# A change to a kernel

A Trainium2 kernel in raw Bass. Each change is traced through the code before it is run; then its result is given, and at the end why.

## The inputs

From the reference program:

~~~python
kernel_name = 'mk_lm_tower_d1_tok_ids1024_r4_de65ca'
~~~

The reference program's inputs, by name, type and shape:

~~~text
x: int32 [128, 128]
L0_tok_weight: float32 [32000, 256]
L0_attn_W_qkv: float32 [256, 768]
L0_attn_qn_w: float32 [256]
L0_attn_kn_w: float32 [256]
L0_attn_W_out: float32 [256, 256]
L0_attn_b_out: float32 [256]
L0_ffn_w_gate: int32 [768, 256]
L0_ffn_w_up: int32 [768, 256]
L0_ffn_w_down: int32 [256, 768]
~~~

## The kernel

This version passes the check below. Parts that the changes do not touch are left out, as marked.

~~~python
from contextlib import ExitStack
import concourse.bass as bass
from concourse import mybir
ALU = mybir.AluOpType
ACT = mybir.ActivationFunctionType
F32 = mybir.dt.float32
F16 = mybir.dt.float16
BF16 = mybir.dt.bfloat16
I32 = mybir.dt.int32
U32 = mybir.dt.uint32
AX_X = mybir.AxisListType.X
P = 128
TILES = 2
BLOCK = 32
HEAD = 16
W_SCALE = 32.0
MAX_VAL = 448.0
MIN_POW = 2.0 ** -6
TO_ULP = 1.5 * 2.0 ** 20
EXPONENT = 0x7F800000
INT8 = 127.0
EPS_LN = 1e-5
EPS_RMS = 1e-6
EPS_DEN = 1e-6
class Group:
    def __init__(self, pair, offset):
        self.pair, self.offset = pair, offset
    def plus(self, n):
        return Group(self.pair, self.offset + n)
    @property
    def slot(self):
        return self.offset % 2
    @property
    def first(self):
        return isinstance(self.pair, int) and self.offset == 0
    def past(self, n):
        return not isinstance(self.pair, int) or self.offset >= n
    def count(self, per, done=0):
        return self.pair * (2 * per) + (self.offset * per + done)
    def slot_count(self, per, done=0):
        return self.pair * per + (self.offset // 2 * per + done)
def lm_tower(nc, tokens, table, w_qkv, qn_w, kn_w, norm_cols, w_out, b_out, w_gate, w_up, w_down, out):
    N, B = tokens.shape
    VOCAB, D = table.shape
    HID = w_gate.shape[1]
    NG = B // TILES
    C = D // P
    J = HID // P
    NB = TILES * D // BLOCK
    HC = P // HEAD
    TOK = TILES * P
    HB = 3
    KVW = P + HC
    assert J % HB == 0 and N == P and D == 256 and TILES == 2 and B % TILES == 0 and HID % P == 0
    ctx = ExitStack()
    with ctx:
        def sb(name, shape, dt):
            return ctx.enter_context(nc.sbuf_tensor(name, shape, dt))
        def ps(name, shape):
            return ctx.enter_context(nc.psum_tensor(name, shape, F32))
        def sem(name):
            return ctx.enter_context(nc.semaphore(name))
# ... lines 63 to 81 left out
        ones_col = sb("ones_col", [P, 1], F32)
# ... lines 83 to 104 left out
        xn = sb("xn", [P, TILES * D], F32)
        x_parts = sb("x_parts", [P, 2, C, TILES, P], F16)
# ... lines 107 to 113 left out
        q_sq = sb("q_sq", [P, C, TOK], F32)
        q_sum = sb("q_sum", [P, TOK], F32)
        q_var = sb("q_var", [P, TILES], F32)
        q_eps = sb("q_eps", [P, TILES], F32)
        kv = sb("kv", [P, TILES, C, KVW], F32)
        den = sb("den", [P, TILES, C, HC], F32)
        rec = sb("rec", [P, TILES, C, HC], F32)
        on = sb("on", [P, TILES, D], F32)
        o_parts = sb("o_parts", [P, 2, C, TILES, P], F16)
# ... lines 123 to 128 left out
        yn = sb("yn", [P, TILES * D], F32)
        y_parts = sb("y_parts", [P, 2, C, TILES, P], F16)
# ... lines 131 to 137 left out
        ps_q = ps("ps_q", [P, 2 * D])
        ps_p = ps("ps_p", [P, 2 * D])
# ... lines 140 to 143 left out
        ps_o = [ps_s, ps_k[1]]
# ... lines 145 to 150 left out
        SET_POOL = 8
# ... lines 152 to 179 left out
        xh_done = sem("xh_done")
        xl_done = sem("xl_done")
# ... lines 182 to 188 left out
        qr_done = sem("qr_done")
        qsq_done = sem("qsq_done")
        qsum_done = sem("qsum_done")
        qss_done = sem("qss_done")
        qvar_done = sem("qvar_done")
        qeps_done = sem("qeps_done")
        kvps_done = sem("kvps_done")
        kv_done = sem("kv_done")
        o_done = sem("o_done")
        den_done = sem("den_done")
        rec_done = sem("rec_done")
        on_done = sem("on_done")
        ot_landed = sem("ot_landed")
        oh_done = sem("oh_done")
        ol_done = sem("ol_done")
        proj_done = sem("proj_done")
        h1_done = sem("h1_done")
# ... lines 206 to 209 left out
        yn_done = sem("yn_done")
        yt_landed = sem("yt_landed")
        yh_done = sem("yh_done")
        yl_done = sem("yl_done")
# ... lines 214 to 218 left out
        down_done = sem("down_done")
        res_done = sem("res_done")
        stored = [sem(f"stored_{s}") for s in range(2)]
        out_v = out.rearrange("(g t p) d -> g p t d", t=TILES, p=P)
        def parts(ap):
            v = ap.rearrange("p (n c t) e -> p n c (t e)", n=2, c=C)
            return v[:, 0], v[:, 1]
        def by_chunk(ap):
            return ap.rearrange("p (t c e) -> p c t e", t=TILES, c=C)
        blocks = lambda ap: ap.rearrange("p (b e) -> p b e", e=BLOCK)
        def spread(ap):
            return ap.unsqueeze(2).to_broadcast([P, NB, BLOCK])
        FIRST_LOOP, LAST_LOOP = 3, NG - 5
        PAIRS = (LAST_LOOP - FIRST_LOOP + 1) // 2
        def run(eng, step):
            for g in range(-4, FIRST_LOOP):
                step(Group(0, g), True, g + 3 >= 0, g + 2 >= 0, g + 1 >= 0, g >= 0, g >= 1)
            with eng.Fori(0, PAIRS) as pair:
                for o in range(2):
                    step(Group(pair, FIRST_LOOP + o), True, True, True, True, True, True)
            for g in range(FIRST_LOOP + 2 * PAIRS, NG + 1):
                step(Group(0, g), g + 4 < NG, g + 3 < NG, g + 2 < NG, g + 1 < NG, g < NG, True)
        block = ctx.enter_context(nc.Block())
        @block.sync
        def _(sp):
            sp.dma_start(idx_all[:, :], tokens).then_inc(idx_landed, 16)
            sp.dma_start(norm_row[:, 0, :], qn_w.partition_broadcast(P)).then_inc(small_landed, 16)
            sp.dma_start(norm_row[:, 1, :], kn_w.partition_broadcast(P)).then_inc(small_landed, 16)
            sp.dma_start(norm_col[:, :, :], norm_cols).then_inc(small_landed, 16)
            sp.dma_start(bias_row[:, :], b_out.partition_broadcast(P)).then_inc(small_landed, 16)
            sp.dma_start(wqkv_f[:, :, :], w_qkv.rearrange("(c p) n -> p c n", p=P)).then_inc(wqkv_landed, 16)
            for t in range(TILES):
                sp.wait_ge(rows_landed[0][t], 16)
            sp.dma_start(wout_f[:, :, :], w_out.rearrange("(c p) n -> p c n", p=P)).then_inc(wout_landed, 16)
            sp.dma_start(gate_i[:, :, :], w_gate.rearrange("(c p) n -> p c n", p=P)).then_inc(ffn_landed, 16)
            sp.dma_start(up_i[:, :, :], w_up.rearrange("(c p) n -> p c n", p=P)).then_inc(ffn_landed, 16)
            sp.dma_start(down_i[:, :, :], w_down.rearrange("(j p) n -> p j n", p=P)).then_inc(ffn_landed, 16)
            def transpose(dst, src, landed):
                sp.sem_inc(transposing, 1)
                sp.dma_start_transpose(dst[:, :, :], src[:, :, :, :, :].rearrange("p n c t e -> p (n c t e)")
                                       ).then_inc(landed, 16)
            def step(g, load, quant, norm, attn, ffn, tail):
                q, a, f, b = g.plus(2), g.plus(1), g, g.plus(-1)
                if ffn:
                    sp.wait_ge(yl_done, f.count(1, 1))
                    transpose(y_t, y_parts, yt_landed)
                if norm:
                    sp.wait_ge(xl_done, q.count(1, 1))
                    transpose(x_t, x_parts, xt_landed)
                if attn:
                    sp.wait_ge(ol_done, a.count(1, 1))
                    transpose(o_t, o_parts, ot_landed)
                if tail:
                    sp.wait_ge(res_done, b.count(1, 1))
                    row = b.count(1)
                    src = result[:, b.slot, :].rearrange("p (t d) -> p t d", t=TILES)
                    if isinstance(row, int):
                        dst = out_v[row]
                    else:
                        dst = out_v[bass.ds(row, 1)].rearrange("g p t d -> (g p) t d")
                    sp.dma_start(dst, src).then_inc(stored[b.slot], 16)
            run(sp, step)
            for s in range(2):
                sp.wait_ge(stored[s], 16 * (NG // 2))
        @block.gpsimd
        def _(pool):
            pool.memset(heads[:, :, :], 1.0).then_inc(set_pool, 1)
            pool.memset(ones_col[:, :], 1.0).then_inc(set_pool, 1)
            pool.memset(minus_half[:, :], -0.5).then_inc(set_pool, 1)
            pool.memset(plus_half[:, :], 0.5).then_inc(set_pool, 1)
            pool.memset(eps_ln[:, :], EPS_LN).then_inc(set_pool, 1)
            pool.memset(eps_k[:, :], EPS_RMS * W_SCALE ** 2).then_inc(set_pool, 1)
            pool.wait_ge(set_pool, 6)
            pool.affine_select(out=heads[:, :, :], in_=heads[:, :, :], compare_op=ALU.is_ge, fill=0.0,
                               base=0, pattern=[[-HEAD, HC], [0, HEAD]], channel_multiplier=1).then_inc(set_pool, 1)
            pool.wait_ge(set_pool, 7)
            pool.affine_select(out=heads[:, :, :], in_=heads[:, :, :], compare_op=ALU.is_ge, fill=0.0,
                               base=HEAD - 1, pattern=[[HEAD, HC], [0, HEAD]], channel_multiplier=-1).then_inc(set_pool, 1)
            pool.wait_ge(idx_landed, 16)
            def step(g, load, quant, norm, attn, ffn, tail):
                m, n, q, a, f, b = g.plus(4), g.plus(3), g.plus(2), g.plus(1), g, g.plus(-1)
                def low_part(fg, j):
                    pool.wait_ge(hh_done, fg.count(J, j + 1))
                    pool.tensor_tensor(hid_l[:, j, :], hid[:, j % HB, :], hid_h[:, j, :],
                                       ALU.subtract).then_inc(hl_done, 1)
                def gather(t):
                    pool.indirect_dma_start(
                        raw[:, m.slot, t * D:(t + 1) * D], None, table,
                        bass.IndirectOffsetOnAxis(ap=idx_now[:, m.slot, t:t + 1].bitcast(U32), axis=0),
                    ).then_inc(rows_landed[m.slot][t], 16)
                if norm:
                    pool.wait_ge(grid_done, q.count(1, 1))
                    if q.past(2):
                        pool.wait_ge(h1_done, q.count(1, -1))
                    pool.tensor_tensor(blocks(h0[:, q.slot, :]), blocks(grid[:, :]), spread(scale[:, :]),
                                       ALU.mult).then_inc(h0_done, 1)
                if load:
                    cols = m.count(TILES)
# ... lines 317 to 320 left out
                    for t in range(TILES):
                        if m.past(2):
                            pool.wait_ge(rows_landed[m.slot][t], m.slot_count(16))
                    pool.tensor_copy(idx_now[:, m.slot, :], src).then_inc(idx_staged, 1)
                if ffn:
                    pool.wait_ge(mv2_done, f.count(TILES, TILES))
# ... lines 327 to 372 left out
                if quant:
                    pool.wait_ge(magic_done, n.count(1, 1))
                    pool.tensor_tensor(shifted[:, :], xs[:, :], magic[:, :], ALU.add).then_inc(shifted_done, 1)
                if ffn:
                    low_part(f, 2)
                    low_part(f, 3)
                if quant:
                    pool.wait_ge(shifted_done, n.count(1, 1))
                    if n.past(1):
                        pool.wait_ge(h0_done, n.count(1))
                    pool.tensor_tensor(grid[:, :], shifted[:, :], magic[:, :], ALU.subtract).then_inc(grid_done, 1)
                if ffn:
                    low_part(f, 4)
            run(pool, step)
        @block.scalar
        def _(act):
            for c in range(C):
                act.wait_ge(wqkv_scaled, 2 * c + 2)
                act.activation(wqkv_h[:, c, :], wqkv_f[:, c, :], ACT.Copy).then_inc(wqkv_high, 1)
            act.wait_ge(wout_landed, 16)
            act.activation(wout_h[:, :, :], wout_f[:, :, :], ACT.Copy, scale=W_SCALE).then_inc(wout_high, 1)
            def step(g, load, quant, norm, attn, ffn, tail):
                q, a, f, b = g.plus(2), g.plus(1), g, g.plus(-1)
                def k_square(t):
                    act.wait_ge(kvp_done, a.count(TILES, t + 1))
                    act.activation(sq_junk[:, t, :], ps_k[t][:, 0:D], ACT.Square, scale=D ** -0.5,
                                   accum_out=k_ssq[:, t:t + 1]).then_inc(ssq_done, 1)
                def k_relu_tile(t):
                    if a.past(1):
                        act.wait_ge(kvps_done, a.count(TILES, t + 1 - TILES))
                    act.activation(k_relu[:, t, :], ps_k[t][:, 0:D], ACT.Relu).then_inc(kr_done, 1)
                def v_tile(t):
                    act.wait_ge(beta_done, a.count(1, 1))
                    act.activation(v_aug[:, t, :, 0:P], ps_k[t][:, D:2 * D].rearrange("p (c e) -> p c e", c=C),
                                   ACT.Copy, scale=v_aug[:, t, 0, P:P + 1]).then_inc(v_done, 1)
                def hidden(j):
                    act.wait_ge(gu_done, f.count(J, j + 1))
                    if f.past(1) or j >= 2:
                        act.wait_ge(hid_done, f.count(J, j + 1 - 2))
                    act.activation(sg[:, j % 2, :], ps_g[j % 2][:, 0, :], ACT.Silu,
                                   scale=1.0 / INT8).then_inc(sg_done, 1)
                def high_part(fg, j):
                    act.wait_ge(hid_done, fg.count(J, j + 1))
                    if fg.past(1):
                        act.wait_ge(down_done, fg.count(J, j + 1 - J))
                    act.activation(hid_h[:, j, :], hid[:, j % HB, :], ACT.Copy).then_inc(hh_done, 1)
                if attn:
                    k_square(0)
                if tail:
                    high_part(b, 5)
                if attn:
                    k_relu_tile(0)
                    k_square(1)
                    k_relu_tile(1)
                if ffn:
                    act.wait_ge(yn_done, f.count(TILES, TILES))
                    if f.past(1):
                        act.wait_ge(yt_landed, f.count(16))
                        act.wait_ge(gu_done, f.count(J))
                    act.activation(y_parts[:, 0], by_chunk(yn[:, :]), ACT.Copy).then_inc(yh_done, 1)
                if attn:
                    act.wait_ge(q_done, a.count(1, 1))
                    if a.past(1):
                        act.wait_ge(o_done, a.count(TILES))
                    act.activation(q_relu[:, :, :], ps_q[:, :].rearrange("p (c n) -> p c n", c=C),
                                   ACT.Relu).then_inc(qr_done, 1)
                    v_tile(0)
                    v_tile(1)
                    if a.past(1):
                        act.wait_ge(qsum_done, a.count(1))
                    act.activation(q_sq[:, :, :], ps_q[:, :].rearrange("p (c n) -> p c n", c=C),
                                   ACT.Square).then_inc(qsq_done, 1)
                    if a.first:
                        act.wait_ge(ffn_landed, 48)
                        act.activation(gate_w[:, :, :], gate_i[:, :, :], ACT.Copy).then_inc(ffn_w_ready, 1)
                        act.activation(up_w[:, :, :], up_i[:, :, :], ACT.Copy).then_inc(ffn_w_ready, 1)
                        act.activation(down_w[:, :, :], down_i[:, :, :], ACT.Copy).then_inc(ffn_w_ready, 1)
                if norm:
                    act.wait_ge(xn_done, q.count(TILES, TILES))
                    if q.past(1):
                        act.wait_ge(xt_landed, q.count(16))
                        act.wait_ge(q_done, q.count(1))
                    act.activation(x_parts[:, 0], by_chunk(xn[:, :]), ACT.Copy).then_inc(xh_done, 1)
                if ffn:
                    hidden(0)
                if attn:
                    act.wait_ge(on_done, a.count(TILES, TILES))
                    if a.past(1):
                        act.wait_ge(ot_landed, a.count(16))
                        act.wait_ge(proj_done, a.count(1))
                    act.activation(o_parts[:, 0], by_chunk(on[:, :, :].rearrange("p t d -> p (t d)")),
                                   ACT.Copy).then_inc(oh_done, 1)
                if ffn:
                    high_part(f, 0)
                    hidden(1)
                    high_part(f, 1)
                    hidden(2)
                    hidden(3)
                    high_part(f, 2)
                    hidden(4)
                    high_part(f, 3)
# ... lines 474 to 477 left out
        def _(dve):
            done = [0]
            def chain(ins):
                done[0] += 1
                ins.then_inc(set_dve, 1)
                dve.wait_ge(set_dve, done[0])
# ... lines 484 to 489 left out
            def scale_wqkv(c):
                dve.wait_ge(wqkv_landed, 16)
                dve.tensor_tensor(wqkv_f[:, c, 0:2 * D], wqkv_f[:, c, 0:2 * D],
                                  sign_row[:, :, :].rearrange("p a d -> p (a d)"), ALU.mult).then_inc(wqkv_scaled, 1)
                dve.tensor_scalar(wqkv_f[:, c, 2 * D:3 * D], wqkv_f[:, c, 2 * D:3 * D], W_SCALE, None,
                                  ALU.mult).then_inc(wqkv_scaled, 1)
            def low_weights():
                for c in range(C):
                    dve.wait_ge(wqkv_high, c + 1)
                    dve.tensor_tensor(wqkv_l[:, c, :], wqkv_f[:, c, :], wqkv_h[:, c, :],
                                      ALU.subtract).then_inc(wqkv_low, 1)
                dve.wait_ge(wout_high, 1)
                dve.scalar_tensor_tensor(wout_l[:, :, :], wout_f[:, :, :], W_SCALE, wout_h[:, :, :],
                                         ALU.mult, ALU.subtract).then_inc(wout_low, 1)
            def masks():
                dve.wait_ge(set_pool, SET_POOL)
                for c in range(C):
                    dve.tensor_scalar(kv_mask[:, c, :], heads[:, :, :].rearrange("p h e -> p (h e)"),
                                      norm_abs[:, c:c + 1], None, ALU.mult).then_inc(masks_ready, 1)
                    dve.tensor_scalar(sum_mask[:, c, :], heads[:, :, 0], norm_abs[:, c:c + 1], None,
                                      ALU.mult).then_inc(masks_ready, 1)
            def step(g, load, quant, norm, attn, ffn, tail):
                n, q, a, f, b = g.plus(3), g.plus(2), g.plus(1), g, g.plus(-1)
                def hidden(fg, j):
                    dve.wait_ge(sg_done, fg.count(J, j + 1))
                    if fg.past(1) or j >= HB:
                        dve.wait_ge(hl_done, fg.count(J, j + 1 - HB))
                    dve.scalar_tensor_tensor(hid[:, j % HB, :], ps_g[j % 2][:, 1, :], 0.5 / INT8, sg[:, j % 2, :],
                                             ALU.mult, ALU.mult).then_inc(hid_done, 1)
                def kv_out(t):
                    if a.first and t == 0:
                        dve.wait_ge(masks_ready, 2 * C)
                    dve.wait_ge(kvps_done, a.count(TILES, t + 1))
                    if a.past(1):
                        dve.wait_ge(o_done, a.count(TILES, t + 1 - TILES))
                    src = ps_kv[t][:, 0:C * (P + 1)].rearrange("p (c e) -> p c e", c=C)
                    dve.tensor_tensor(kv[:, t, :, 0:P], src[:, :, 0:P], kv_mask[:, :, :], ALU.mult).then_inc(kv_done, 1)
                    dve.tensor_tensor(kv[:, t, :, P:KVW], src[:, :, P:P + 1].to_broadcast([P, C, HC]),
                                      sum_mask[:, :, :], ALU.mult).then_inc(kv_done, 1)
                def normalise():
                    dve.wait_ge(qeps_done, a.count(1, 1))
                    for t in range(TILES):
                        dve.wait_ge(o_done, a.count(TILES, t + 1))
                        src = ps_o[t][:, 0:C * KVW].rearrange("p (c e) -> p c e", c=C)
                        dve.tensor_scalar(den[:, t, :, :], src[:, :, P:KVW], q_eps[:, t:t + 1], None,
                                          ALU.add).then_inc(den_done, 1)
                    for t in range(TILES):
                        dve.wait_ge(den_done, a.count(TILES, t + 1))
                        dve.reciprocal(rec[:, t, :, :], den[:, t, :, :]).then_inc(rec_done, 1)
                    if a.past(1):
                        dve.wait_ge(ol_done, a.count(1))
                    for t in range(TILES):
                        dve.wait_ge(rec_done, a.count(TILES, t + 1))
                        src = ps_o[t][:, 0:C * KVW].rearrange("p (c e) -> p c e", c=C)
                        dve.tensor_tensor(on[:, t, :].rearrange("p (c h e) -> p c h e", c=C, h=HC),
                                          src[:, :, 0:P].rearrange("p c (h e) -> p c h e", h=HC),
                                          rec[:, t, :, :].unsqueeze(3).to_broadcast([P, C, HC, HEAD]),
                                          ALU.mult).then_inc(on_done, 1)
                if ffn:
                    dve.wait_ge(proj_done, f.count(1, 1))
                    dve.wait_ge(bias_done, f.count(1, 1))
                    dve.scalar_tensor_tensor(h1[:, f.slot, :], ps_p[:, :], W_SCALE ** -2, h0[:, f.slot, :],
                                             ALU.mult, ALU.add).then_inc(h1_done, 1)
                    dve.wait_ge(h1_done, f.count(1, 1))
                    for t in range(TILES):
                        dve.bn_stats(stats2[:, t, :], h1[:, f.slot, t * D:(t + 1) * D]).then_inc(stats2_done, 1)
                    if f.past(1):
# ... lines 557 to 567 left out
                    dve.wait_ge(stats1_done, q.count(TILES, TILES))
                    dve.sem_inc(seen, 1)
                    for t in range(TILES):
                        dve.bn_aggr(mv1[:, t, :], stats1[:, t, :]).then_inc(mv1_done, 1)
                    if q.first:
                        masks()
                if ffn:
                    dve.wait_ge(rstd2_done, f.count(1, 1))
                    if f.past(1):
                        dve.wait_ge(yh_done, f.count(1))
                        dve.wait_ge(yl_done, f.count(1))
                    for t in range(TILES):
                        dve.tensor_scalar(yn[:, t * D:(t + 1) * D], h1[:, f.slot, t * D:(t + 1) * D],
                                          mv2[:, t, 0:1], rstd2[:, t:t + 1], ALU.subtract,
                                          ALU.mult).then_inc(yn_done, 1)
                    dve.wait_ge(yh_done, f.count(1, 1))
                    dve.tensor_tensor(y_parts[:, 1], by_chunk(yn[:, :]), y_parts[:, 0], ALU.subtract).then_inc(yl_done, 1)
                if norm:
                    dve.wait_ge(rstd1_done, q.count(1, 1))
                    if q.past(1):
                        dve.wait_ge(xh_done, q.count(1))
                        dve.wait_ge(xl_done, q.count(1))
                    for t in range(TILES):
                        dve.tensor_scalar(xn[:, t * D:(t + 1) * D], h0[:, q.slot, t * D:(t + 1) * D],
                                          mv1[:, t, 0:1], rstd1[:, t:t + 1], ALU.subtract,
                                          ALU.mult).then_inc(xn_done, 1)
                if attn:
                    kv_out(0)
                    kv_out(1)
                    dve.wait_ge(qsq_done, a.count(1, 1))
                    if a.past(1):
                        dve.wait_ge(qss_done, a.count(1))
                    dve.tensor_tensor(q_sum[:, :], q_sq[:, 0, :], q_sq[:, 1, :], ALU.add).then_inc(qsum_done, 1)
                if norm:
                    dve.wait_ge(xh_done, q.count(1, 1))
                    dve.tensor_tensor(x_parts[:, 1], by_chunk(xn[:, :]), x_parts[:, 0], ALU.subtract).then_inc(xl_done, 1)
                if attn:
                    dve.wait_ge(qss_done, a.count(1, 1))
                    dve.tensor_scalar(q_var[:, :], ps_q[:, 0:TILES], EPS_DEN ** 2 / D,
                                      EPS_DEN ** 2 * EPS_RMS * W_SCALE ** 2, ALU.mult, ALU.add).then_inc(qvar_done, 1)
                if quant:
                    for t in range(TILES):
                        dve.wait_ge(rows_landed[n.slot][t], n.slot_count(16, 16))
                    dve.tensor_reduce(amax[:, :], blocks(raw[:, n.slot, :]), AX_X, ALU.max,
                                      apply_absolute_value=True).then_inc(amax_done, 1)
                if attn:
                    normalise()
                if ffn:
                    hidden(f, 0)
                if quant:
                    dve.wait_ge(amax_done, n.count(1, 1))
                    if n.past(1):
                        dve.wait_ge(h0_done, n.count(1))
                    dve.tensor_scalar(scale[:, :], amax[:, :], 1.0 / MAX_VAL, 2.0 ** -126, ALU.mult,
                                      ALU.max).then_inc(scale_done, 1)
                    dve.wait_ge(scale_done, n.count(1, 1))
                    if n.past(1):
                        dve.wait_ge(xs_done, n.count(1))
                    dve.reciprocal(inv_scale[:, :], scale[:, :]).then_inc(inv_done, 1)
                    if n.first:
                        scale_wqkv(0)
                if attn:
                    dve.wait_ge(oh_done, a.count(1, 1))
                    dve.tensor_tensor(o_parts[:, 1], by_chunk(on[:, :, :].rearrange("p t d -> p (t d)")),
                                      o_parts[:, 0], ALU.subtract).then_inc(ol_done, 1)
                if ffn:
                    hidden(f, 1)
                if quant:
                    dve.wait_ge(xs_done, n.count(1, 1))
                    dve.tensor_scalar(pow2[:, :].bitcast(I32), xs[:, :].bitcast(I32), EXPONENT, None,
                                      ALU.bitwise_and).then_inc(pow2_done, 1)
                    dve.wait_ge(pow2_done, n.count(1, 1))
                    if n.past(1):
                        dve.wait_ge(grid_done, n.count(1))
                    dve.tensor_scalar(magic[:, :], pow2[:, :], MIN_POW, TO_ULP, ALU.max, ALU.mult).then_inc(magic_done, 1)
                    if n.first:
                        scale_wqkv(1)
# ... lines 645 to 647 left out
                if tail:
# ... lines 649 to 651 left out
                    dve.scalar_tensor_tensor(result[:, b.slot, :], ps_d[:, :, :].rearrange("p t d -> p (t d)"),
                                             2.0 / INT8, h1[:, b.slot, :], ALU.mult, ALU.add).then_inc(res_done, 1)
                if ffn:
                    hidden(f, 3)
                if attn:
                    dve.wait_ge(xn_done, a.count(TILES, TILES))
                    rows = h0[:, a.slot, :].rearrange("p (t d) -> p t d", t=TILES)
                    dve.tensor_tensor(rows, rows, bias_row[:, :].unsqueeze(1).to_broadcast([P, TILES, D]),
                                      ALU.add).then_inc(bias_done, 1)
                if ffn:
                    hidden(f, 4)
            run(dve, step)
        @block.tensor
        def _(pe):
            pe.wait_ge(set_pool, SET_POOL)
            def high_products(dst, x, w_h, w_l):
                for c in range(C):
                    pe.matmul(dst, *order(x, w_h, c), start=(c == 0), stop=False)
                    pe.matmul(dst, *order(x, w_l, c), start=False, stop=False)
            def low_products(dst, x, w_h):
                for c in range(C):
                    last = pe.matmul(dst, *order(x, w_h, c), start=False, stop=(c == C - 1))
                return last
            def order(x, w, c):
                return (w(c), x(c)) if x(c).shape[1] == TOK else (x(c), w(c))
            def step(g, load, quant, norm, attn, ffn, tail):
                a, f, b = g.plus(1), g, g.plus(-1)
                def project_kv(t):
                    if t == 0:
                        if a.past(1):
                            pe.wait_ge(kv_done, a.count(2 * TILES))
                    else:
                        if a.past(1):
                            pe.wait_ge(on_done, a.count(TILES))
                    xt = [lambda c, s=s: s[:, c, t * P:(t + 1) * P] for s in parts(x_t[:, :, :])]
                    w = [lambda c, s=s: s[:, c, D:3 * D] for s in (wqkv_h, wqkv_l)]
                    if t == 0:
                        if a.first:
                            pe.wait_ge(wqkv_low, C)
                        pe.wait_ge(xt_landed, a.count(16, 16))
                    high_products(ps_k[t][:, :], xt[0], w[0], w[1])
                    low_products(ps_k[t][:, :], xt[1], w[0]).then_inc(kvp_done, 1)
                def down(fg, j):
                    pe.wait_ge(hl_done, fg.count(J, j + 1))
                    if j == 0:
                        if fg.past(1):
                            pe.wait_ge(res_done, fg.count(1))
                    for t in range(TILES):
                        for n, part in enumerate((hid_h, hid_l)):
                            last = pe.matmul(ps_d[:, t, :], part[:, j, t * P:(t + 1) * P], down_w[:, j, :],
                                             start=(j == 0 and t == 0 and n == 0),
                                             stop=(j == J - 1 and t == TILES - 1 and n == 1), skip_group_check=True)
                    last.then_inc(down_done, 1)
                def gate_up(j):
                    if f.past(1) or j >= 2:
                        pe.wait_ge(hid_done, f.count(J, j + 1 - 2))
                    if f.first and j == 0:
                        pe.wait_ge(ffn_w_ready, 3)
                    if j == 0:
                        pe.wait_ge(yt_landed, f.count(16, 16))
                    for n, part in enumerate(parts(y_t[:, :, :])):
                        for m, w in enumerate((gate_w, up_w)):
                            for c in range(C):
                                last = pe.matmul(ps_g[j % 2][:, m, :], w[:, c, j * P:(j + 1) * P], part[:, c, :],
                                                 start=(n == 0 and m == 0 and c == 0),
                                                 stop=(n == 1 and m == 1 and c == C - 1), skip_group_check=True)
                    last.then_inc(gu_done, 1)
                def kv_product(t):
                    pe.wait_ge(v_done, a.count(TILES, t + 1))
                    for c in range(C):
                        last = pe.matmul(ps_kv[t][:, c * (P + 1):(c + 1) * (P + 1)],
                                         k_relu[:, t, c * P:(c + 1) * P], v_aug[:, t, c, :], start=True, stop=True)
                    last.then_inc(kvps_done, 1)
                def attend(t):
                    pe.wait_ge(kv_done, a.count(2 * TILES, 2 * t + 2))
                    if t == 0:
                        pe.wait_ge(qr_done, a.count(1, 1))
                    for c in range(C):
                        last = pe.matmul(ps_o[t][:, c * KVW:(c + 1) * KVW], q_relu[:, c, t * P:(t + 1) * P],
                                         kv[:, t, c, :], start=True, stop=True)
                    last.then_inc(o_done, 1)
                if attn:
                    project_kv(0)
                    project_kv(1)
                    if a.past(1):
                        pe.wait_ge(qvar_done, a.count(1))
                    for m in range(C):
                        w = [lambda c, s=s: s[:, c, m * P:(m + 1) * P] for s in (wqkv_h, wqkv_l)]
                        xt = [lambda c, s=s: s[:, c, :] for s in parts(x_t[:, :, :])]
                        high_products(ps_q[:, m * TOK:(m + 1) * TOK], xt[0], w[0], w[1])
                        last = low_products(ps_q[:, m * TOK:(m + 1) * TOK], xt[1], w[0])
                    last.then_inc(q_done, 1)
                if tail:
                    down(b, 1)
                    down(b, 2)
                if attn:
                    if a.past(1):
                        pe.wait_ge(on_done, a.count(TILES, 1 - TILES))
                    kv_product(0)
                    kv_product(1)
                if tail:
                    down(b, 3)
                if attn:
                    attend(0)
                    pe.wait_ge(qsum_done, a.count(1, 1))
                    for t in range(TILES):
                        last = pe.matmul(ps_q[:, t:t + 1], q_sum[:, t * P:(t + 1) * P], ones_col[:, :],
                                         start=True, stop=True)
                    last.then_inc(qss_done, 1)
                    attend(1)
                if ffn:
                    gate_up(0)
                    gate_up(1)
                if tail:
                    down(b, 4)
                if ffn:
                    gate_up(2)
                if tail:
                    down(b, 5)
                if ffn:
                    gate_up(3)
                    down(f, 0)
                    gate_up(4)
                if attn:
                    pe.wait_ge(ot_landed, a.count(16, 16))
                    if a.past(1):
                        pe.wait_ge(h1_done, a.count(1))
                    if a.first:
                        pe.wait_ge(wout_low, 1)
                    w = [lambda c, s=s: s[:, c, :] for s in (wout_h, wout_l)]
                    for t in range(TILES):
                        ot = [lambda c, s=s: s[:, c, t * P:(t + 1) * P] for s in parts(o_t[:, :, :])]
                        high_products(ps_p[:, t * D:(t + 1) * D], ot[0], w[0], w[1])
                        last = low_products(ps_p[:, t * D:(t + 1) * D], ot[1], w[0])
                    last.then_inc(proj_done, 1)
                if ffn:
                    gate_up(5)
            run(pe, step)
def kernel(**inputs):
# ... lines 791 to 810 left out
    for name, a in laid_out.items():
        a = np.ascontiguousarray(a)
        arrays[name] = a
        args.append(nc.dram_tensor(name, a.shape, mb.dt.from_np(a.dtype), kind="ExternalInput").ap())
    n, b = laid_out["tokens"].shape
    d = laid_out["table"].shape[1]
    args.append(nc.dram_tensor("out", (b * n, d), mb.dt.float32, kind="ExternalOutput").ap())
# ... lines 818 to 821 left out
~~~

## The check

Each version is built for the chip and then run in the instruction-level simulator with its race detector on. The run must end, and the outputs must be finite and agree with the reference within bounds. A version can fail by a data race, a semaphore race, a deadlock, NaN or inf, wrong values, a read of memory that it has not written, or a refusal by the build. The simulator fills memory that was never written with NaN and refuses most reads of bytes that still belong to an earlier tile.

## Change 1, to the kernel above

~~~diff
--- before.py
+++ after.py
@@ -225,6 +225,8 @@
             return v[:, 0], v[:, 1]
         def by_chunk(ap):
             return ap.rearrange("p (t c e) -> p c t e", t=TILES, c=C)
+        def chunks(ap):
+            return ap.rearrange("p (c e) -> p c e", c=C)
         blocks = lambda ap: ap.rearrange("p (b e) -> p b e", e=BLOCK)
         def spread(ap):
             return ap.unsqueeze(2).to_broadcast([P, NB, BLOCK])
@@ -260,13 +262,13 @@
             def step(g, load, quant, norm, attn, ffn, tail):
                 q, a, f, b = g.plus(2), g.plus(1), g, g.plus(-1)
                 if ffn:
-                    sp.wait_ge(yl_done, f.count(1, 1))
+                    sp.wait_ge(yl_done, f.count(TILES, TILES))
                     transpose(y_t, y_parts, yt_landed)
                 if norm:
                     sp.wait_ge(xl_done, q.count(1, 1))
                     transpose(x_t, x_parts, xt_landed)
                 if attn:
-                    sp.wait_ge(ol_done, a.count(1, 1))
+                    sp.wait_ge(ol_done, a.count(TILES, TILES))
                     transpose(o_t, o_parts, ot_landed)
                 if tail:
                     sp.wait_ge(res_done, b.count(1, 1))
@@ -425,23 +427,24 @@
                     k_square(1)
                     k_relu_tile(1)
                 if ffn:
-                    act.wait_ge(yn_done, f.count(TILES, TILES))
                     if f.past(1):
                         act.wait_ge(yt_landed, f.count(16))
                         act.wait_ge(gu_done, f.count(J))
-                    act.activation(y_parts[:, 0], by_chunk(yn[:, :]), ACT.Copy).then_inc(yh_done, 1)
+                    for t in range(TILES):
+                        act.wait_ge(yn_done, f.count(TILES, t + 1))
+                        act.activation(y_parts[:, 0, :, t, :], chunks(yn[:, t * D:(t + 1) * D]), ACT.Copy).then_inc(yh_done, 1)
                 if attn:
                     act.wait_ge(q_done, a.count(1, 1))
+                    if a.past(1):
+                        act.wait_ge(qsum_done, a.count(1))
+                    act.activation(q_sq[:, :, :], ps_q[:, :].rearrange("p (c n) -> p c n", c=C),
+                                   ACT.Square).then_inc(qsq_done, 1)
+                    v_tile(0)
+                    v_tile(1)
                     if a.past(1):
                         act.wait_ge(o_done, a.count(TILES))
                     act.activation(q_relu[:, :, :], ps_q[:, :].rearrange("p (c n) -> p c n", c=C),
                                    ACT.Relu).then_inc(qr_done, 1)
-                    v_tile(0)
-                    v_tile(1)
-                    if a.past(1):
-                        act.wait_ge(qsum_done, a.count(1))
-                    act.activation(q_sq[:, :, :], ps_q[:, :].rearrange("p (c n) -> p c n", c=C),
-                                   ACT.Square).then_inc(qsq_done, 1)
                     if a.first:
                         act.wait_ge(ffn_landed, 48)
                         act.activation(gate_w[:, :, :], gate_i[:, :, :], ACT.Copy).then_inc(ffn_w_ready, 1)
@@ -456,12 +459,12 @@
                 if ffn:
                     hidden(0)
                 if attn:
-                    act.wait_ge(on_done, a.count(TILES, TILES))
                     if a.past(1):
                         act.wait_ge(ot_landed, a.count(16))
                         act.wait_ge(proj_done, a.count(1))
-                    act.activation(o_parts[:, 0], by_chunk(on[:, :, :].rearrange("p t d -> p (t d)")),
-                                   ACT.Copy).then_inc(oh_done, 1)
+                    for t in range(TILES):
+                        act.wait_ge(on_done, a.count(TILES, t + 1))
+                        act.activation(o_parts[:, 0, :, t, :], chunks(on[:, t, :]), ACT.Copy).then_inc(oh_done, 1)
                 if ffn:
                     high_part(f, 0)
                     hidden(1)
@@ -526,25 +529,27 @@
                     dve.tensor_tensor(kv[:, t, :, 0:P], src[:, :, 0:P], kv_mask[:, :, :], ALU.mult).then_inc(kv_done, 1)
                     dve.tensor_tensor(kv[:, t, :, P:KVW], src[:, :, P:P + 1].to_broadcast([P, C, HC]),
                                       sum_mask[:, :, :], ALU.mult).then_inc(kv_done, 1)
-                def normalise():
-                    dve.wait_ge(qeps_done, a.count(1, 1))
-                    for t in range(TILES):
-                        dve.wait_ge(o_done, a.count(TILES, t + 1))
-                        src = ps_o[t][:, 0:C * KVW].rearrange("p (c e) -> p c e", c=C)
-                        dve.tensor_scalar(den[:, t, :, :], src[:, :, P:KVW], q_eps[:, t:t + 1], None,
-                                          ALU.add).then_inc(den_done, 1)
-                    for t in range(TILES):
-                        dve.wait_ge(den_done, a.count(TILES, t + 1))
-                        dve.reciprocal(rec[:, t, :, :], den[:, t, :, :]).then_inc(rec_done, 1)
-                    if a.past(1):
-                        dve.wait_ge(ol_done, a.count(1))
-                    for t in range(TILES):
-                        dve.wait_ge(rec_done, a.count(TILES, t + 1))
-                        src = ps_o[t][:, 0:C * KVW].rearrange("p (c e) -> p c e", c=C)
-                        dve.tensor_tensor(on[:, t, :].rearrange("p (c h e) -> p c h e", c=C, h=HC),
-                                          src[:, :, 0:P].rearrange("p c (h e) -> p c h e", h=HC),
-                                          rec[:, t, :, :].unsqueeze(3).to_broadcast([P, C, HC, HEAD]),
-                                          ALU.mult).then_inc(on_done, 1)
+                def normaliser(t):
+                    dve.wait_ge(o_done, a.count(TILES, t + 1))
+                    src = ps_o[t][:, 0:C * KVW].rearrange("p (c e) -> p c e", c=C)
+                    dve.tensor_scalar(den[:, t, :, :], src[:, :, P:KVW], q_eps[:, t:t + 1], None,
+                                      ALU.add).then_inc(den_done, 1)
+                def inverse(t):
+                    dve.wait_ge(den_done, a.count(TILES, t + 1))
+                    dve.reciprocal(rec[:, t, :, :], den[:, t, :, :]).then_inc(rec_done, 1)
+                def normalise(t):
+                    if a.past(1):
+                        dve.wait_ge(ol_done, a.count(TILES, t + 1 - TILES))
+                    dve.wait_ge(rec_done, a.count(TILES, t + 1))
+                    src = ps_o[t][:, 0:C * KVW].rearrange("p (c e) -> p c e", c=C)
+                    dve.tensor_tensor(on[:, t, :].rearrange("p (c h e) -> p c h e", c=C, h=HC),
+                                      src[:, :, 0:P].rearrange("p c (h e) -> p c h e", h=HC),
+                                      rec[:, t, :, :].unsqueeze(3).to_broadcast([P, C, HC, HEAD]),
+                                      ALU.mult).then_inc(on_done, 1)
+                def attention_low(t):
+                    dve.wait_ge(oh_done, a.count(TILES, t + 1))
+                    dve.tensor_tensor(o_parts[:, 1, :, t, :], chunks(on[:, t, :]), o_parts[:, 0, :, t, :],
+                                      ALU.subtract).then_inc(ol_done, 1)
                 if ffn:
                     dve.wait_ge(proj_done, f.count(1, 1))
                     dve.wait_ge(bias_done, f.count(1, 1))
@@ -574,14 +579,15 @@
                 if ffn:
                     dve.wait_ge(rstd2_done, f.count(1, 1))
                     if f.past(1):
-                        dve.wait_ge(yh_done, f.count(1))
-                        dve.wait_ge(yl_done, f.count(1))
+                        dve.wait_ge(yl_done, f.count(TILES))
                     for t in range(TILES):
                         dve.tensor_scalar(yn[:, t * D:(t + 1) * D], h1[:, f.slot, t * D:(t + 1) * D],
                                           mv2[:, t, 0:1], rstd2[:, t:t + 1], ALU.subtract,
                                           ALU.mult).then_inc(yn_done, 1)
-                    dve.wait_ge(yh_done, f.count(1, 1))
-                    dve.tensor_tensor(y_parts[:, 1], by_chunk(yn[:, :]), y_parts[:, 0], ALU.subtract).then_inc(yl_done, 1)
+                    for t in range(TILES):
+                        dve.wait_ge(yh_done, f.count(TILES, t + 1))
+                        dve.tensor_tensor(y_parts[:, 1, :, t, :], chunks(yn[:, t * D:(t + 1) * D]),
+                                          y_parts[:, 0, :, t, :], ALU.subtract).then_inc(yl_done, 1)
                 if norm:
                     dve.wait_ge(rstd1_done, q.count(1, 1))
                     if q.past(1):
@@ -591,35 +597,25 @@
                         dve.tensor_scalar(xn[:, t * D:(t + 1) * D], h0[:, q.slot, t * D:(t + 1) * D],
                                           mv1[:, t, 0:1], rstd1[:, t:t + 1], ALU.subtract,
                                           ALU.mult).then_inc(xn_done, 1)
-                if attn:
-                    kv_out(0)
-                    kv_out(1)
-                    dve.wait_ge(qsq_done, a.count(1, 1))
-                    if a.past(1):
-                        dve.wait_ge(qss_done, a.count(1))
-                    dve.tensor_tensor(q_sum[:, :], q_sq[:, 0, :], q_sq[:, 1, :], ALU.add).then_inc(qsum_done, 1)
-                if norm:
-                    dve.wait_ge(xh_done, q.count(1, 1))
-                    dve.tensor_tensor(x_parts[:, 1], by_chunk(xn[:, :]), x_parts[:, 0], ALU.subtract).then_inc(xl_done, 1)
-                if attn:
-                    dve.wait_ge(qss_done, a.count(1, 1))
-                    dve.tensor_scalar(q_var[:, :], ps_q[:, 0:TILES], EPS_DEN ** 2 / D,
-                                      EPS_DEN ** 2 * EPS_RMS * W_SCALE ** 2, ALU.mult, ALU.add).then_inc(qvar_done, 1)
                 if quant:
                     for t in range(TILES):
                         dve.wait_ge(rows_landed[n.slot][t], n.slot_count(16, 16))
                     dve.tensor_reduce(amax[:, :], blocks(raw[:, n.slot, :]), AX_X, ALU.max,
                                       apply_absolute_value=True).then_inc(amax_done, 1)
                 if attn:
-                    normalise()
-                if ffn:
-                    hidden(f, 0)
+                    dve.wait_ge(qsq_done, a.count(1, 1))
+                    if a.past(1):
+                        dve.wait_ge(qss_done, a.count(1))
+                    dve.tensor_tensor(q_sum[:, :], q_sq[:, 0, :], q_sq[:, 1, :], ALU.add).then_inc(qsum_done, 1)
                 if quant:
                     dve.wait_ge(amax_done, n.count(1, 1))
                     if n.past(1):
                         dve.wait_ge(h0_done, n.count(1))
                     dve.tensor_scalar(scale[:, :], amax[:, :], 1.0 / MAX_VAL, 2.0 ** -126, ALU.mult,
                                       ALU.max).then_inc(scale_done, 1)
+                if attn:
+                    kv_out(0)
+                if quant:
                     dve.wait_ge(scale_done, n.count(1, 1))
                     if n.past(1):
                         dve.wait_ge(xs_done, n.count(1))
@@ -627,9 +623,26 @@
                     if n.first:
                         scale_wqkv(0)
                 if attn:
-                    dve.wait_ge(oh_done, a.count(1, 1))
-                    dve.tensor_tensor(o_parts[:, 1], by_chunk(on[:, :, :].rearrange("p t d -> p (t d)")),
-                                      o_parts[:, 0], ALU.subtract).then_inc(ol_done, 1)
+                    kv_out(1)
+                if attn:
+                    dve.wait_ge(qss_done, a.count(1, 1))
+                    dve.tensor_scalar(q_var[:, :], ps_p[:, 0:TILES], EPS_DEN ** 2 / D,
+                                      EPS_DEN ** 2 * EPS_RMS * W_SCALE ** 2, ALU.mult, ALU.add).then_inc(qvar_done, 1)
+                    dve.wait_ge(qeps_done, a.count(1, 1))
+                    normaliser(0)
+                    inverse(0)
+                    normaliser(1)
+                    normalise(0)
+                    inverse(1)
+                    normalise(1)
+                    attention_low(0)
+                if ffn:
+                    hidden(f, 0)
+                if attn:
+                    attention_low(1)
+                if norm:
+                    dve.wait_ge(xh_done, q.count(1, 1))
+                    dve.tensor_tensor(x_parts[:, 1], by_chunk(xn[:, :]), x_parts[:, 0], ALU.subtract).then_inc(xl_done, 1)
                 if ffn:
                     hidden(f, 1)
                 if quant:
@@ -734,7 +747,7 @@
                     project_kv(0)
                     project_kv(1)
                     if a.past(1):
-                        pe.wait_ge(qvar_done, a.count(1))
+                        pe.wait_ge(qr_done, a.count(1))
                     for m in range(C):
                         w = [lambda c, s=s: s[:, c, m * P:(m + 1) * P] for s in (wqkv_h, wqkv_l)]
                         xt = [lambda c, s=s: s[:, c, :] for s in parts(x_t[:, :, :])]
@@ -749,18 +762,21 @@
                         pe.wait_ge(on_done, a.count(TILES, 1 - TILES))
                     kv_product(0)
                     kv_product(1)
+                if attn:
+                    if a.past(1):
+                        pe.wait_ge(h1_done, a.count(1))
+                    pe.wait_ge(qsum_done, a.count(1, 1))
+                    for t in range(TILES):
+                        last = pe.matmul(ps_p[:, t:t + 1], q_sum[:, t * P:(t + 1) * P], ones_col[:, :],
+                                         start=True, stop=True)
+                    last.then_inc(qss_done, 1)
+                    attend(0)
+                    attend(1)
+                if ffn:
+                    gate_up(0)
                 if tail:
                     down(b, 3)
-                if attn:
-                    attend(0)
-                    pe.wait_ge(qsum_done, a.count(1, 1))
-                    for t in range(TILES):
-                        last = pe.matmul(ps_q[:, t:t + 1], q_sum[:, t * P:(t + 1) * P], ones_col[:, :],
-                                         start=True, stop=True)
-                    last.then_inc(qss_done, 1)
-                    attend(1)
-                if ffn:
-                    gate_up(0)
+                if ffn:
                     gate_up(1)
                 if tail:
                     down(b, 4)
@@ -773,9 +789,8 @@
                     down(f, 0)
                     gate_up(4)
                 if attn:
+                    pe.wait_ge(qvar_done, a.count(1, 1))
                     pe.wait_ge(ot_landed, a.count(16, 16))
-                    if a.past(1):
-                        pe.wait_ge(h1_done, a.count(1))
                     if a.first:
                         pe.wait_ge(wout_low, 1)
                     w = [lambda c, s=s: s[:, c, :] for s in (wout_h, wout_l)]
~~~

### Trace

1. The diff in order.
 - `chunks`: a new view, [P, D] to [P, C, P].
 - SP: `yl_done` and `ol_done` waits become TILES per group.
 - ACT: y and o high parts go per tile (`yh_done`, `oh_done`). `q_sq` and both `v_tile` calls move ahead of the `o_done` wait and `q_relu`.
 - DVE: `normalise` is split into `normaliser`, `inverse` and `normalise`, and the o low part becomes `attention_low`, with `ol_done` per tile.
 - DVE: y low goes per tile, and the `yh_done` wait before `yn` is dropped.
 - DVE: `amax`, `q_sum`, `scale`, `kv_out`, `inv_scale`, `q_var` and x low are reordered. `q_var` now reads `ps_p[:, 0:TILES]`.
 - PE: the `ps_q` overwrite waits on `qr_done` instead of `qvar_done`. The q_sum matmuls write `ps_p` after `h1_done`, before `attend(0)`, and `down(b, 3)` follows `gate_up(0)`.
 - PE: the projection waits on `qvar_done`.

2. Shapes. `y_parts[:, 0, :, t, :]` is [P, 2, 128]. `chunks(yn[:, t*D:(t+1)*D])` is [P, 2, 128], with columns c*128+e of tile t. `by_chunk` maps (t c e) the same way, so the elements match. `on[:, t, :]` is [P, 256] and fits too. All are SBUF to SBUF with a partition-first dim, on ACT and DVE, so the operands are legal.

3. Rescaled semaphores. Per group `yh_done`, `yl_done`, `oh_done` and `ol_done` now rise by 2, each from one in-order engine. For f=0, SP waits `yl_done` >= 2; for f=5, >= 12. `yn` waits `f.count(TILES)` = 2f. `normalise(t)` waits 2a+t-1, which at a=1, t=0 is 1: the first low part of a=0. Every printed waiter is converted. Pool's middle section (lines 327 to 372) is left out, so a waiter there cannot be seen.

4. Is `yn` overwritten while ACT still reads it, now that the `yh_done` wait is gone? DVE in the previous group ran `dve.wait_ge(yh_done, f.count(TILES, t + 1))` for both tiles, after both ACT reads. `yl_done` at 2f covers the DVE reads. That earlier wait on the same queue orders the accesses.

5. `y_parts` reuse. ACT waits `yt_landed` >= 16f before tile 0, and DVE's low write for tile 0 waits on ACT's tile 0, so the old transpose has read the whole buffer. SP starts the next one only at 2f+2. `y_t` is guarded by `act.wait_ge(gu_done, f.count(J))`, which still precedes both ACT writes. For o, the `ot_landed` and `proj_done` waits precede both writes in the same way.

6. ACT reorder. `v_tile(0)` used to stand behind `o_done`, which implied that the previous `kv_product` had finished reading `v_aug`. Is that lost? `k_relu_tile(t)` waits `kvps_done` at 2a+t-1, for both t, earlier on ACT. At a=1 these are 1 and 2, covering both products of a=0. `q_sq` keeps its `qsum_done` wait and `q_relu` its `o_done` wait.

7. `ps_q` reuse. Its readers are now only `q_sq` and `q_relu`, and PE waits `qr_done` >= a. For `q_sq`, PE already waited `qsum_done` of the previous group, which DVE raised after `qsq_done`. Both reads are ordered before the next matmul, and the DVE read of this bank has gone with the move.

8. `ps_p` now has two uses per group. Its [P, 512] fp32 fill one bank. The old projection a-1 is read by h1 of f=a-1. PE waits `h1_done` >= a, at g=0 >= 1, before the q_sum matmuls, and DVE issues that h1 at the top of step g, needing `proj_done` and `bias_done` from step g-1. The two one-column matmuls each have `start=True`; the second clears bits, not data (the Trainium skill, PSUM page), so column 0 survives. DVE reads after `qss_done`. The projection waits `qvar_done` >= a+1 before overwriting, and its own `start=True` makes the stale bits harmless. A matmul and DVE on one bank at once would be a collision by that page; these waits exclude it in both directions.

9. Other PSUM tenants. `ps_o` is `[ps_s, ps_k[1]]`; the `ps_kv` assignment is left out. `attend(0)` still waits `kv_done` 4a+2 and `attend(1)` 4a+4, and `kv_product` keeps `v_done` and `on_done`. ACT's reads of `ps_k[t]` still precede `v_done`, so the pairs that old code separated remain separated. `q_relu` is now later, but `attend(0)` still waits `qr_done`.

10. `on` and `o_parts`. For a=1, `normalise(0)` needs `ol_done` >= 1, `normalise(1)` >= 2. `den` and `rec` are each written and waited by tile: `inverse(0)` waits 2a+1, `normalise(1)` waits `rec_done` 2a+2. Two normalisers both follow the `qeps_done` wait.

11. Cycle test, middle step g=4 (a=5, f=4). PE: project 5, q 5, down(3,1), down(3,2), kv products, q_sum matmuls, attends, gate_up(0). DVE: h1(4), y low, xn, amax, q_sum, scale, kv_out(0), inv, kv_out(1), q_var. `q_sum` needs `q_sq`, which needs `q_done` only. Does moving q_sum ahead of `kv_out(0)` close a loop? PE products need `v_done` and the previous `on_done`, not this `kv_done`. PE's q_sum matmuls need `qsum_done`, issued before `kv_out`. No loop.

12. DVE `attention_low(0)` waits ACT's o high part, which stands behind ACT `hidden(0)`, which needs `gu_done` of gate_up(0). That needs y transposed (DVE y low earlier) and `hid_done` 6f-1 = 23, group 3's fifth. PE reaches gate_up(0) after `attend(1)`, whose `kv_done` is raised before these DVE waits. No `hidden(f, 0)` is needed by it. It closes.

13. `down(b, 3)` after gate_up(0): a dependant in the same step is `high_part(f, 3)`, with `down_done` 6f-2, late on ACT. The result of b waits for all downs, and DVE meets that after `hidden(f, 1)`. gate_up(0) and gate_up(1) need only work from group b.

14. x low now follows `attention_low(1)`. SP queues y, x, o transposes; o needs `ol_done`, already raised before x low, so SP waits on x and then goes on. PE needs `xt_landed` next step and `ot_landed` late. Pool may wait on `transposing` in omitted lines; printed lines show no such wait. `inv_scale` earlier needs `h0_done` at n, from Pool's head of the step, and `xs_done` of the previous group.

15. Edges. At g=-1, `a.past(1)` is false and so skips the guards, `masks` ran at g=-2, and x low of q=0 ran before `project_kv`. At g=NG-1 attn is off; gate_up(0), down(b,3), gate_up(1) run in order. At g=NG only tail downs and the result remain.

16. Weighing. Every printed reuse has a wait. The riskiest new access is the q_sum result in `ps_p`, closed by `h1_done` before it and `pe.wait_ge(qvar_done, a.count(1, 1))` after it. The remaining doubt is a hidden Pool wait that the later x low part could turn into a cycle. The forecast is a pass.

Verdict before the run: it passes the check (chance of passing: 84 in 100).

### Result

The version passed the check.

## Why change 1 passed

A near version failed with a data race:

~~~text
PsumBankConflict: PSUM bank conflict (core 0): PE WRITE(ps_q) and the earlier Activation READ(ps_q) both use PSUM bank 2, partitions 0-31, and nothing orders them: the earlier instruction is Activation instruction #12 and engine PE is only synchronized with Activation instructions through #11.
Prior Instruction I-836 : ACT Activation out=[dt.float32@q_relu_set:[[512, 128], [1, 512]]] in=[dt.float32@ps_q_set:[[512, 128], [1, 512]], 0, 1, 0] func=ActivationFunctionType.Relu  update:S[qr_done]++1
[cut]
~~~

From that version to this one:

~~~diff
--- before.py
+++ after.py
@@ -627,5 +627,5 @@
                 if attn:
                     dve.wait_ge(qss_done, a.count(1, 1))
-                    dve.tensor_scalar(q_var[:, :], ps_q[:, 0:TILES], EPS_DEN ** 2 / D,
+                    dve.tensor_scalar(q_var[:, :], ps_p[:, 0:TILES], EPS_DEN ** 2 / D,
                                       EPS_DEN ** 2 * EPS_RMS * W_SCALE ** 2, ALU.mult, ALU.add).then_inc(qvar_done, 1)
                     dve.wait_ge(qeps_done, a.count(1, 1))
@@ -748,5 +748,5 @@
                     project_kv(1)
                     if a.past(1):
-                        pe.wait_ge(qvar_done, a.count(1))
+                        pe.wait_ge(qr_done, a.count(1))
                     for m in range(C):
                         w = [lambda c, s=s: s[:, c, m * P:(m + 1) * P] for s in (wqkv_h, wqkv_l)]
@@ -764,7 +764,9 @@
                     kv_product(1)
                 if attn:
+                    if a.past(1):
+                        pe.wait_ge(h1_done, a.count(1))
                     pe.wait_ge(qsum_done, a.count(1, 1))
                     for t in range(TILES):
-                        last = pe.matmul(ps_q[:, t:t + 1], q_sum[:, t * P:(t + 1) * P], ones_col[:, :],
+                        last = pe.matmul(ps_p[:, t:t + 1], q_sum[:, t * P:(t + 1) * P], ones_col[:, :],
                                          start=True, stop=True)
                     last.then_inc(qss_done, 1)
@@ -788,7 +790,6 @@
                     gate_up(4)
                 if attn:
+                    pe.wait_ge(qvar_done, a.count(1, 1))
                     pe.wait_ge(ot_landed, a.count(16, 16))
-                    if a.past(1):
-                        pe.wait_ge(h1_done, a.count(1))
                     if a.first:
                         pe.wait_ge(wout_low, 1)
~~~

The riskiest place is the small q_sum product. Change 1 moves `q_relu`, which reads `ps_q`, behind `q_sq` and both `v_tile` calls (its `o_done` wait moves with it), and moves the product ahead of `attend(0)`, where PE waits `qr_done`.

The near version still wrote that product to `ps_q[:, t:t + 1]`. Its `qsum_done` wait implies `q_sq` only. Counting ACT from 1 (three weight copies, one `x_parts` copy, then k_square, k_relu, k_square, k_relu, `q_sq`, two `v_tile`) makes the first `q_relu` #12. PE knows ACT through #11, the second `v_tile`, from `v_done`. The message names exactly this Relu read and a PE write of bank 2. In the kernel before change 1, `q_relu` preceded `q_sq` on ACT, and `attend(0)` waited `qr_done` before the product.

Here the product goes to `ps_p[:, t:t + 1]`. `pe.wait_ge(h1_done, a.count(1))` orders it after the previous group's h1 read, and `pe.wait_ge(qvar_done, a.count(1, 1))` holds the projection until DVE has read `ps_p` for `q_var`. The `qr_done` wait before the next `ps_q` products repeats what `attend(0)` of the previous group already established.

The deciding rule is that two engines' accesses to one bank and quadrant must be ordered. The message enforces it; the Trainium skill's PSUM page states it for the chip (chip not run).

The trace in hindsight. Steps 7 and 8 decided it: they order `ps_q` and `ps_p` reuse on both sides. Step 7 does not say that a product left in `ps_q` would meet the later `q_relu`.

Step 11 is false at "which needs `q_done` only": `q_sq` also waits `qsum_done` of the previous group, which closes no loop. Step 13 is false at "gate_up(0) and gate_up(1) need only work from group b": gate_up(0) also waits `yt_landed` at `f.count(16, 16)`, group f's own transpose. Step 15 is false at "only tail downs and the result remain": at g=NG ACT also runs `high_part(b, 5)` and SP stores the result.

Step 9's "the pairs that old code separated remain separated" is a guess, since the `ps_kv` assignment is left out. Step 13's wait before the result is also left out. The pass settles, for the simulator, step 16's doubt about a hidden Pool wait forming a cycle.

To carry over. When a PSUM read is moved later on its engine and a write to the same bank is moved earlier on PE, check that the writer's waits still cover that read; if the write goes to another bank instead, check that bank's previous reader and next writer.
